# A change to a kernel

A Trainium2 kernel in raw Bass. Each change is traced through the code before it is run; then its result is given, and at the end why.

## The inputs

From the reference program:

~~~python
kernel_name = 'mk_seq_preln_d1_jaxref_r4_45c061'
~~~

The reference program's inputs, by name, type and shape:

~~~text
L0_attn_x: float32 [4, 512, 512]
L0_attn_Wq: float32 [512, 512]
L0_attn_Wk: float32 [512, 512]
L0_attn_Wv: float32 [512, 512]
L0_attn_Wo: float32 [512, 512]
L0_attn_Wg1: float32 [512, 32]
L0_attn_Wg2: float32 [32, 512]
L0_attn_norm_weight: float32 [512]
L0_ffn_gate_W_packed: int32 [4096, 256]
L0_ffn_gate_scales: float32 [4096, 16]
L0_ffn_up_W_packed: int32 [4096, 256]
L0_ffn_up_scales: float32 [4096, 16]
L0_ffn_down_W_packed: int32 [512, 2048]
L0_ffn_down_scales: float32 [512, 128]
~~~

## The kernel

This version passes the check below. Parts that the changes do not touch are left out, as marked.

~~~python
from contextlib import ExitStack
import numpy as np
import concourse.bass as bass
from concourse import mybir
from concourse.alu_op_type import AluOpType as ALU
ACT = mybir.ActivationFunctionType
F32 = mybir.dt.float32
F32R = mybir.dt.float32r
F16 = mybir.dt.float16
I32 = mybir.dt.int32
P = 128
BATCH, SEQ, EMBED = 4, 512, 512
HEADS, HD = 16, 32
MLP = 4096
KT = EMBED // P
CHUNKS = SEQ // P
TILES = BATCH * CHUNKS
QB = 4
BLK = 256
BLOCKS = MLP // BLK
UNITS = 3
PAIRS = 2 * BLOCKS
ROWS = TILES // 2
OPS = 7
# ... lines 25 to 27 left out
LN_EPS, RMS_EPS = 1e-5, 1e-6
RSQRT_SEED = 1597463007.0
GATE, UP, DOWN = range(UNITS)
# ... lines 31 to 33 left out
UNIT_BITS, UNIT_SCALE, UNIT_PARTS = (5, 7, 9), (6, 8, 10), (7, 9, 11)
# ... lines 35 to 54 left out
def build(nc, x, wq, wk, wv, wo, wg1, wg2, norm_w, packed, scales,
          rot, mask, decay_q, decay_k, lam_c, ident, out):
    ctx = ExitStack()
    with ctx:
        def sb(name, shape, dt=F32, scope=ctx):
            return scope.enter_context(nc.sbuf_tensor(name, shape, dt))
        def sem(name):
            return ctx.enter_context(nc.semaphore(name))
# ... lines 63 to 82 left out
        wuh = sb("wuh", [P, 2, OPS, P], F32R)
        wul = sb("wul", [P, 2, OPS, P], F32R)
        wdh = sb("wdh", [P, 2, 512], F32R)
        wdl = sb("wdl", [P, 2, 512], F32R)
        with ExitStack() as att:
            xn = sb("xn", [P, 512], F32, att)
            xth = sb("xth", [P, KT, P], F32R, att)
            sq = sb("sq", [P, 512], F32, att)
            oth = sb("oth", [P, KT, P], F32R, att)
            wo_h = sb("wo_h", [P, KT, 512], F32R, att)
            wo_l = sb("wo_l", [P, KT, 512], F32R, att)
            xg = sb("xg", [P, 512], F32, att)
            tg = sb("tg", [P, 512], F32, att)
            rb = sb("rb", [P, 2, 512], F32, att)
            qa = sb("qa", [P, 2, 512], F32, att)
            xtl = sb("xtl", [P, KT, P], F32R, att)
            kd = sb("kd", [P, 512], F32, att)
            g1s = sb("g1s", [P, KT, 4, HD], F32R, att)
            g2s = sb("g2s", [P, 512], F32R, att)
            g4 = sb("g4", [P, P], F32R, att)
            g4h = sb("g4h", [P, P], F32R, att)
            rotT = sb("rotT", [P, 2, CHUNKS, HD], F32, att)
            qr = sb("qr", [P, 2, 512], F32, att)
            dqT = sb("dqT", [P, KT, P], F32, att)
            qT = sb("qT", [P, KT, P], F32, att)
            kT = sb("kT", [P, KT, P], F32, att)
            maskT = sb("maskT", [P, QB, 512], F32, att)
            vs = sb("vs", [P, 2, 512], F32, att)
            qdT = sb("qdT", [P, KT, P], F32, att)
            st = sb("st", [P, KT, HD], F32, att)
            pr = sb("pr", [P, QB, 512], F32, att)
            otl = sb("otl", [P, KT, P], F32R, att)
            nw = sb("nw", [P, KT], F32, att)
            dkT = sb("dkT", [P, HEADS], F32, att)
            lamT = sb("lamT", [P, KT], F32, att)
            ms = sb("ms", [P, HEADS], F32, att)
            rr = sb("rr", [P, HEADS], F32, att)
            g1_in = pr[:, 1, 0:KT * HD].rearrange("p (k d) -> p k d", k=KT)
            g2_in = pr[:, 0, :]
        hx = [sb(f"hx{n}", [P, 512]) for n in range(4)]
        hh = [sb(f"hh{n}", [P, 512], F32R) for n in range(4)]
        hl = [sb(f"hl{n}", [P, 512], F32R) for n in range(4)]
        cxa = sb("cxa", [P, 512])
        cxb = sb("cxb", [P, 512])
        xoh1 = sb("xoh1", [P, OPS, 2, 512], F32R)
# ... lines 128 to 138 left out
        def x1_group(k):
            return X1_ORDER[k // 4], 2 * (k % 4), min(2, OPS - 2 * (k % 4)), x_stage[k // 4]
        bank = [ctx.enter_context(nc.psum_tensor(f"bank{n}", [P, 512], F32)) for n in range(8)]
        BQ, BK, BS, BV, BO = bank[0], bank[1], bank[2:6], bank[6], bank[7]
        GA, GB, GC = bank[0], bank[1], bank[6]
        UA, UB, UC = bank[2], bank[3], bank[4]
        BY = [bank[5], bank[7]]
        BY_LAST = [bank[n] for n in (5, 7, 0, 1, 6, 3, 5, 7)]
        BX = [bank[n] for n in X1_BANKS]
# ... lines 148 to 166 left out
        s_r1 = sem("s_r1")
        s_r2 = sem("s_r2")
        s_st0 = sem("s_st0")
        xn_done = sem("xn_done")
        xt_ps, xt_hi, xt_lo = sem("xt_ps"), sem("xt_hi"), sem("xt_lo")
        qk_ps, g1_ps, v_ps, gate_ps = sem("qk_ps"), sem("g1_ps"), sem("v_ps"), sem("gate_ps")
        g_hi, g_lo = sem("g_hi"), sem("g_lo")
        qk_silu = sem("qk_silu")
        v_sb, gate_tanh = sem("v_sb"), sem("gate_tanh")
        rope_a, rope_b, rope_c = sem("rope_a"), sem("rope_b"), sem("rope_c")
        kd_done = sem("kd_done")
        qkt_ps, qt_sb, kt_sb, qd_sb = sem("qkt_ps"), sem("qt_sb"), sem("kt_sb"), sem("qd_sb")
        score_ps, prob_sb = sem("score_ps"), sem("prob_sb")
        inter_ps, o_ps, kv_ps = sem("inter_ps"), sem("o_ps"), sem("kv_ps")
        oT_sb, ob_ps = sem("oT_sb"), sem("ob_ps")
        st_scaled, st_done = sem("st_scaled"), sem("st_done")
        xg_done, sq_done, ms_done, on_done = (sem("xg_done"), sem("sq_done"), sem("ms_done"),
                                              sem("on_done"))
        ot_ps, ot_hi, ot_lo, wo_ps = sem("ot_ps"), sem("ot_hi"), sem("ot_lo"), sem("wo_ps")
# ... lines 186 to 190 left out
        x1t_ps, x1t_hi, x1t_lo = sem("x1t_ps"), sem("x1t_hi"), sem("x1t_lo")
# ... lines 192 to 198 left out
        NT = 11
        def batches(eng, body, passage):
            for b in range(BATCH):
                for c in range(CHUNKS - 2 * (b == BATCH - 1)):
                    body(b, c)
            passage()
        def near_end(b, c, ahead):
            return isinstance(b, int) and b * CHUNKS + c + ahead >= TILES
        def at_start(b, c):
            return isinstance(b, int) and b == 0 and c == 0
        def wait(eng, signal, count):
            if not isinstance(count, int) or count > 0:
                eng.wait_ge(signal, count)
        def kvs(b, c):
            return b * (CHUNKS - 1) + c
# ... lines 214 to 218 left out
            def load_x(b):
                sp.dma_start(acc[:, 4 * b:4 * b + 4, :], xv[:, 4 * b:4 * b + 4, :]
                             ).then_inc(s_x[b], 16)
            def load_w(n, slot):
                for h in range(2):
                    sp.dma_start(w_in[:, slot, 1024 * h:1024 * h + 1024]
                                 .rearrange("p (k n) -> p k n", k=2),
                                 w_view[n][:, 2 * h:2 * h + 2, :]).then_inc(s_w[n][h], 16)
# ... lines 227 to 245 left out
            def load_unit(q, u):
                k = q * UNITS + u
                wait(sp, dq_bits, 5 * k)
                sp.dma_start(pk, packed[bass.ds(k, 1), :, :].rearrange("a p w -> p (a w)")
                             ).then_inc(s_pk, 16)
                wait(sp, dq_f, k)
                src = scales[bass.ds(k, 1), :, :].rearrange("a r w -> (a r) w")
                sp.dma_start(sc, src.unsqueeze(1).broadcast_to([8, 16, 512])
                             ).then_inc(s_sc, 16)
# ... lines 255 to 266 left out
        def _(act):
            A = nc.scalar.activation
            act.dma_start(idt[:], ident).then_inc(s_id, 16)
            act.dma_start(g1_in, wg1.rearrange("(k p) n -> p k n", p=P)).then_inc(s_g1, 16)
            def weight_hi(n, slot, h):
                act.wait_ge(s_w[n][h], 16)
                A(w_hi[n][:, 2 * h:2 * h + 2, :],
                  w_in[:, slot, 1024 * h:1024 * h + 1024].rearrange("p (k n) -> p k n", k=2),
                  ACT.Copy).then_inc(s_whi, 1)
            def wo_hi():
                act.wait_ge(s_nw, 16)
                for h in range(2):
                    act.wait_ge(s_w[3][h], 16)
                for k in range(KT):
                    A(w_hi[3][:, k, :], w_in[:, 0, 512 * k:512 * k + 512], ACT.Copy,
                      scale=nw[:, k:k + 1]).then_inc(s_whi, 1)
            def norm1(t, ln):
                act.wait_ge(s_r1, ln)
                act.wait_ge(xt_ps, t)
                A(xn[:], acc[:, bass.ds(t, 1), :].rearrange("p a d -> p (a d)"), ACT.Identity,
                  bias=nm1[:, bass.ds(t, 1)], scale=r1[:, bass.ds(t, 1)]).then_inc(xn_done, 1)
            def xt_hi_(t):
                act.wait_ge(xt_ps, t + 1)
                if t == 1:
                    A(oth[:], BO[:].rearrange("p (k t) -> p k t", k=KT), ACT.Copy
                      ).then_inc(xt_hi, 1)
                    return
                if t == 2:
                    act.wait_ge(v_ps, 1)
                    A(xth[:], BO[:].rearrange("p (k t) -> p k t", k=KT), ACT.Copy
                      ).then_inc(xt_hi, 1)
                    return
                act.wait_ge(v_ps, t)
                A(xth[:], BV[:].rearrange("p (k t) -> p k t", k=KT), ACT.Copy).then_inc(xt_hi, 1)
            def gate_low(t):
                act.wait_ge(g1_ps, t + 1)
                act.wait_ge(gate_ps, t)
                A(g4h[96:128, :], BS[3][96:128, 0:P], ACT.Copy)
                A(g4[0:96, :], BS[3][0:96, 0:P], ACT.Copy).then_inc(g_hi, 1)
            def silu_qk(t):
                act.wait_ge(qk_ps, t + 1)
                if not (isinstance(t, int) and t == 0):
                    act.wait_ge(rope_c, t)
                A(qa[:, 0, :], BQ[:], ACT.Silu)
                A(qa[:, 1, :], BK[:], ACT.Silu).then_inc(qk_silu, 1)
            def v_copy(t, par):
                act.wait_ge(v_ps, t + 1)
                if not (isinstance(t, int) and t < 2):
                    act.wait_ge(o_ps, t - 1)
                A(vs[:, par, :], BV[:], ACT.Copy).then_inc(v_sb, 1)
            def tanh_gate(t):
                act.wait_ge(gate_ps, t + 1)
                act.wait_ge(xg_done, t)
                A(tg[:], BS[3][:], ACT.Tanh, scale=0.5).then_inc(gate_tanh, 1)
            def ot_copy(t):
                act.wait_ge(o_ps, t + 1)
                act.wait_ge(on_done, t)
                A(xg[:], BO[:], ACT.Copy).then_inc(oT_sb, 1)
            def square(t):
                act.wait_ge(xg_done, t + 1)
                act.wait_ge(ot_ps, t)
                A(sq[:], xg[:], ACT.Square).then_inc(sq_done, 1)
            def ot_hi_(t):
                act.wait_ge(ot_ps, t + 1)
                act.wait_ge(wo_ps, t)
                A(oth[:], BO[:].rearrange("p (k t) -> p k t", k=KT), ACT.Copy).then_inc(ot_hi, 1)
            def wide_hi(k, n, dst, piece):
                act.wait_ge(s_sum, 4 * n + 4)
                A(dst[:, piece, :, :], ws[:, piece, :, :], ACT.Copy).then_inc(dq_hi, 1)
            def down_hi(k, piece):
                act.wait_ge(dq_f, k + 1)
                A(wdh[:, piece, :].rearrange("p (s m) -> p s m", s=4), ws[:, piece, 0:4, :],
                  ACT.Copy).then_inc(dq_hi, 1)
            act.wait_ge(s_id, 16)
            A(tg[:, 0:1], idt[:, 0:1], ACT.Silu)
# ... lines 342 to 347 left out
            norm1(1, 1)
            weight_hi(2, 2, 0)
            act.wait_ge(s_g1, 16)
            A(g1s[:], g1_in.unsqueeze(2).broadcast_to([P, KT, 4, HD]), ACT.Copy).then_inc(s_ghi, 1)
            weight_hi(2, 2, 1)
            silu_qk(0)
            xt_hi_(1)
            gate_low(0)
            act.wait_ge(s_g2, 16)
            A(g2s[:], g2_in, ACT.Copy).then_inc(s_ghi, 1)
            v_copy(0, 0)
            tanh_gate(0)
            def x1t_hi_(g):
                i, op, n, _ = x1_group(g)
                p, j = i // 4, i % 4
                act.wait_ge(x1t_ps, g + 1)
                A(xoh[p][:, op:op + n, :, P * j:P * j + P],
                  BX[g][:, 0:2 * n * P].rearrange("p (o a t) -> p o a t", o=n, a=2), ACT.Copy
                  ).then_inc(x1t_hi, 1)
            def qk_copies(t):
                act.wait_ge(qkt_ps, t + 1)
                act.wait_ge(score_ps, QB * t)
                A(qT[:], BS[0][:].rearrange("p (k t) -> p k t", k=KT), ACT.Copy).then_inc(qt_sb, 1)
                A(kT[:], BS[1][:].rearrange("p (k t) -> p k t", k=KT), ACT.Copy).then_inc(kt_sb, 1)
            def tile(b, c):
                t = CHUNKS * b + c
                if not at_start(b, c):
                    tanh_gate(t)
                qk_copies(t)
                if at_start(b, c):
                    norm1(2, 2)
                silu_qk(t + 1)
                gate_low(t + 1)
                if at_start(b, c):
                    xt_hi_(2)
                v_copy(t + 1, (c + 1) % 2)
                if not at_start(b, c):
                    ot_hi_(t - 1)
                    xt_hi_(t + 2)
                if not near_end(b, c, 3) and t != 1:
                    norm1(t + 3, 2 if t == 0 else 3 if t < 5 else 4 if t < 9 else 5)
                if t == 0:
# ... lines 390 to 401 left out
            def copy(dst, src, signal):
                A(dst, src[:], ACT.Copy).then_inc(signal, 1)
            def gelu_of(n, src):
                A(hx[n][:], src[:], ACT.Gelu_apprx_tanh).then_inc(h_gelu[n], 1)
            def high_of(n, pair):
                act.wait_ge(h_prod[n], pair + 1)
                A(hh[n][:], hx[n][:], ACT.Copy).then_inc(h_hi[n], 1)
            def x1(first, last):
                for g in range(first, last + 1):
                    x1t_hi_(g)
            def passage():
                s, t = TILES - 2, TILES - 1
                tanh_gate(s)
                qk_copies(s)
                silu_qk(t)
                gate_low(t)
                ot_hi_(s - 1)
                v_copy(t, t % 2)
                x1(0, 2)
                ot_copy(s)
                x1(3, 5)
                square(s)
# ... lines 424 to 465 left out
            def pair(q, p):
                P_ = 2 * q + p
# ... lines 468 to 522 left out
        def _(dve):
            V = nc.vector
            def newton(steps, v, n, r, base, scale, eps):
                vv, tt = nt_v[:, 0:n], nt_t[:, 0:n]
                k = [0]
                def done(ins):
                    k[0] += 1
                    ins.then_inc(steps, 1)
                    dve.wait_ge(steps, base + k[0])
                done(V.tensor_scalar(vv, v, scale, eps, ALU.mult, ALU.add))
# ... lines 533 to 541 left out
            def stats(first, last):
                for t in range(first, last):
                    V.bn_stats(bst1[:, t, :], acc[:, t, :]).then_inc(s_bn1, 1)
            def stats_r(first, last, turn):
                for t in range(first, last):
                    dve.wait_ge(s_bn1, t + 1)
                    V.bn_aggr(ln1[:, t, :], bst1[:, t, :]).then_inc(s_ln1, 1)
                dve.wait_ge(s_ln1, last)
                rows = slice(first, last)
                newton(s_ntl, ln1[:, rows, 1], last - first, r1[:, rows], NT * turn, 1.0, LN_EPS)
                for t in range(first, last, CHUNKS):
                    rows = slice(t, min(t + CHUNKS, last))
                    V.scalar_tensor_tensor(out=nm1[:, rows], in0=ln1[:, rows, 0], scalar=-1.0,
                                           in1=r1[:, rows], op0=ALU.mult, op1=ALU.mult
                                           ).then_inc(s_r1, 1)
            def weight_lo(n, slot, h):
                dve.wait_ge(s_whi, 2 * n + h + 1)
                V.tensor_tensor(w_lo[n][:, 2 * h:2 * h + 2, :],
                                w_in[:, slot, 1024 * h:1024 * h + 1024]
                                .rearrange("p (k n) -> p k n", k=2),
                                w_hi[n][:, 2 * h:2 * h + 2, :].bitcast(F32),
                                ALU.subtract).then_inc(s_wlo, 1)
            def wo_lo():
                dve.wait_ge(s_nw, 16)
                for k in range(KT):
                    dve.wait_ge(s_whi, 6 + k + 1)
                    V.scalar_tensor_tensor(out=w_lo[3][:, k, :],
                                           in0=w_in[:, 0, 512 * k:512 * k + 512],
                                           scalar=nw[:, k:k + 1], in1=w_hi[3][:, k, :].bitcast(F32),
                                           op0=ALU.mult, op1=ALU.subtract).then_inc(s_wlo, 1)
            def xt_lo_(t):
                dve.wait_ge(xt_hi, t + 1)
                if t == 1:
                    V.tensor_tensor(otl[:], BO[:].rearrange("p (k t) -> p k t", k=KT),
                                    oth[:].bitcast(F32), ALU.subtract).then_inc(xt_lo, 1)
                    return
                if t == 2:
                    V.tensor_tensor(xtl[:], BO[:].rearrange("p (k t) -> p k t", k=KT),
                                    xth[:].bitcast(F32), ALU.subtract).then_inc(xt_lo, 1)
                    return
                V.tensor_tensor(xtl[:], BV[:].rearrange("p (k t) -> p k t", k=KT),
                                xth[:].bitcast(F32), ALU.subtract).then_inc(xt_lo, 1)
            def gate_low(t):
                dve.wait_ge(g_hi, t + 1)
                V.tensor_tensor(g4[96:128, :], BS[3][96:128, 0:P], g4h[96:128, :].bitcast(F32),
                                ALU.subtract).then_inc(g_lo, 1)
            def gated(t):
                dve.wait_ge(ob_ps, t + 1)
                dve.wait_ge(gate_tanh, t + 1)
                dve.wait_ge(on_done, t)
                V.scalar_tensor_tensor(out=xg[:], in0=tg[:], scalar=1.0, in1=BS[2][:],
                                       op0=ALU.add, op1=ALU.mult).then_inc(xg_done, 1)
            def normed(t):
                dve.wait_ge(sq_done, t + 1)
                V.tensor_reduce(ms[:], sq[:].rearrange("p (h d) -> p h d", d=HD),
                                mybir.AxisListType.X, ALU.add).then_inc(ms_done, 1)
                dve.wait_ge(ms_done, t + 1)
                newton(s_nt, ms[:], HEADS, rr[:], NT * t, 1.0 / HD, 4 * RMS_EPS)
                V.tensor_tensor(sq[:].rearrange("p (h d) -> p h d", d=HD),
                                xg[:].rearrange("p (h d) -> p h d", d=HD),
                                rr[:].unsqueeze(2).broadcast_to([P, HEADS, HD]),
                                ALU.mult).then_inc(on_done, 1)
            def ot_lo_(t):
                dve.wait_ge(ot_hi, t + 1)
                V.tensor_tensor(otl[:], BO[:].rearrange("p (k t) -> p k t", k=KT),
                                oth[:].bitcast(F32), ALU.subtract).then_inc(ot_lo, 1)
            def add_x1(t):
                dve.wait_ge(wo_ps, t + 1)
                row = acc[:, bass.ds(t, 1), :].rearrange("p a d -> p (a d)")
                wo = BS[2] if t == TILES - 1 else BS[1] if t >= TILES - 3 else BK
                V.tensor_tensor(row, row, wo[:], ALU.add).then_inc(x1_done, 1)
                dve.wait_ge(x1_done, t + 1)
                V.bn_stats(bst1[:, bass.ds(t, 1), :].rearrange("p a d -> p (a d)"), row
                           ).then_inc(bst_done, 1)
# ... lines 616 to 631 left out
            def unit_scale(k):
                dve.wait_ge(dq_bits, 5 * k + 5)
                dve.wait_ge(s_sc, 16 * k + 16)
                wait(dve, dq_lo, 2 * k)
                V.scalar_tensor_tensor(out=ws[:, :, 0:4, :].rearrange("p a s m -> p a (s m)"),
                                       in0=nib.bitcast(F16).rearrange("p (w a) -> p a w", a=2),
                                       scalar=16384.0,
                                       in1=sc.unsqueeze(1).broadcast_to([P, 2, 512]),
                                       op0=ALU.mult, op1=ALU.mult).then_inc(dq_f, 1)
            def stats2(n):
                first, last = LN2_ROWS[n], LN2_ROWS[n + 1]
                rows = slice(first, last)
                dve.wait_ge(bst_done, last)
                for t in range(first, last):
                    V.bn_aggr(ln2[:, t, :], bst1[:, t, :]).then_inc(ln2_done, 1)
                dve.wait_ge(ln2_done, last)
                newton(s_ntl, ln2[:, rows, 1], last - first, r2[:, rows], NT * (4 + n), 1.0,
                       LN_EPS)
                V.scalar_tensor_tensor(out=nm2[:, rows], in0=ln2[:, rows, 0], scalar=-1.0,
                                       in1=r2[:, rows], op0=ALU.mult, op1=ALU.mult
                                       ).then_inc(s_r2, 1)
            def rope_of(b, c, t, ct):
                flat = "p a (h d) -> p (a h) d"
                dve.wait_ge(qk_silu, t + 1)
                dve.wait_ge(qkt_ps, t)
                if b is not None:
                    dve.wait_ge(kd_done, kvs(b, min(c + 1, CHUNKS - 1)))
                V.tensor_tensor(qr[:].rearrange(flat, d=HD), qa[:].rearrange(flat, d=HD),
                                rotT[:, 0, ct, :].unsqueeze(1).broadcast_to([P, 2 * HEADS, HD]),
                                ALU.mult).then_inc(rope_a, 1)
# ... lines 662 to 670 left out
            weight_lo(2, 2, 0)
            dve.wait_ge(s_ghi, 1)
            V.tensor_tensor(g1s[:, :, 2, :], g1_in, g1s[:, :, 2, :].bitcast(F32),
                            ALU.subtract).then_inc(s_glo, 1)
            weight_lo(2, 2, 1)
            dve.wait_ge(s_rot, 16)
            rope_of(None, 0, 0, 0)
            xt_lo_(1)
            gate_low(0)
            dve.wait_ge(s_x[0], 16)
            stats(2, 4)
            dve.wait_ge(s_ghi, 2)
            V.tensor_tensor(g2s[32:64, :], g2_in[32:64, :], g2s[32:64, :].bitcast(F32),
                            ALU.subtract).then_inc(s_glo, 1)
            stats_r(2, 4, 1)
            dve.wait_ge(s_x[1], 16)
            stats(4, 8)
            dve.wait_ge(s_tab, 16 * 4)
            def decayed_q(t):
                dve.wait_ge(qt_sb, t + 1)
                dve.wait_ge(o_ps, t)
                V.tensor_tensor(qdT[:], BS[0][:].rearrange("p (k t) -> p k t", k=KT), dqT[:],
                                ALU.mult).then_inc(qd_sb, 1)
            def masked(t):
                for r in range(QB):
                    dve.wait_ge(score_ps, QB * t + r + 1)
                    V.tensor_tensor(pr[:, r, :], BS[r][:], maskT[:, r, :],
                                    ALU.mult).then_inc(prob_sb, 1)
            def state(b, c, src):
                dve.wait_ge(kv_ps, kvs(b, c) + 1)
                if c:
                    dve.wait_ge(st_scaled, b * (CHUNKS - 2) + c)
                else:
                    dve.wait_ge(inter_ps, b * (CHUNKS - 1))
                kv = src[:, 0:KT * HD].rearrange("p (g d) -> p g d", g=KT)
                if c:
                    V.tensor_tensor(st[:], st[:], kv, ALU.add).then_inc(st_done, 1)
                else:
                    V.tensor_copy(st[:], kv).then_inc(st_done, 1)
            def x1t_lo_(g):
                i, op, n, _ = x1_group(g)
                p, j = i // 4, i % 4
                dve.wait_ge(x1t_hi, g + 1)
                if g == 2:
                    dve.wait_ge(x1t_ps, 4)
                if g == 19:
                    dve.wait_ge(wo_ps, TILES)
                part = (slice(None), slice(op, op + n), slice(None), slice(P * j, P * j + P))
                V.tensor_tensor(xol[p][part],
                                BX[g][:, 0:2 * n * P].rearrange("p (o a t) -> p o a t", o=n, a=2),
                                xoh[p][part].bitcast(F32), ALU.subtract).then_inc(x1t_lo, 1)
            def tile(b, c):
                t = CHUNKS * b + c
                if not at_start(b, c):
                    normed(t - 1)
                decayed_q(t)
                gate_low(t + 1)
                if at_start(b, c):
                    xt_lo_(2)
                rope_of(b, c, t + 1, (c + 1) % CHUNKS)
                if not at_start(b, c):
                    ot_lo_(t - 1)
                masked(t)
                if not at_start(b, c):
                    xt_lo_(t + 2)
                    add_x1(t - 1)
# ... lines 737 to 759 left out
            def add_y(pair, rows, j):
                dve.wait_ge(y_ps, ROWS * pair + j + 1)
                row = acc[:, ROWS * rows + j, :]
                V.tensor_tensor(row, row, BY[j % 2][:], ALU.add).then_inc(y_add, 1)
            def add_y_last(j):
                dve.wait_ge(y_ps, ROWS * (PAIRS - 1) + j + 1)
                row = acc[:, ROWS + j, :]
                V.tensor_tensor(row, row, BY_LAST[j][:], ALU.add).then_inc(y_add, 1)
            def total(dst, a, b, signal):
                V.tensor_tensor(dst, a[:], b, ALU.add).then_inc(signal, 1)
            def prod(n, src, pair):
                dve.wait_ge(h_gelu[n], pair + 1)
                V.tensor_tensor(hx[n][:], hx[n][:], src[:], ALU.mult).then_inc(h_prod[n], 1)
            def low_of(n, pair):
                dve.wait_ge(h_hi[n], pair + 1)
                V.tensor_tensor(hl[n][:], hx[n][:], hh[n][:].bitcast(F32), ALU.subtract
                                ).then_inc(h_lo[n], 1)
            def up_22(pair):
                dve.wait_ge(u_copy, 3 * pair + 3)
                dve.wait_ge(u_ps, 7 * pair + 5)
                total(cxa[:], UC, cxa[:], u_sum)
                dve.wait_ge(u_sum, 3 * pair + 2)
                prod(C22, cxa, pair)
            def up_21(pair):
                dve.wait_ge(u_ps, 7 * pair + 6)
                prod(C21, UA, pair)
            def up_12(pair):
                dve.wait_ge(u_ps, 7 * pair + 7)
                total(UC[:], UC, cxb[:], u_sum)
            def x1(first, last):
                for g in range(first, last + 1):
                    x1t_lo_(g)
            def passage():
                s, t = TILES - 2, TILES - 1
                normed(s - 1)
                decayed_q(s)
                gate_low(t)
                ot_lo_(s - 1)
                rope_of(BATCH - 1, s % CHUNKS, t, t % CHUNKS)
                masked(s)
                x1(0, 3)
                gated(s)
                x1(4, 5)
# ... lines 803 to 845 left out
            def pair(q, p):
                P_ = 2 * q + p
                ready = isinstance(q, int) and q == 0
                last = isinstance(q, int) and q == BLOCKS - 1
                def y(j):
                    add_y(P_ - 1, 1 - p, j)
# ... lines 852 to 922 left out
            def decay_k_(b, c, t):
                pool.wait_ge(rope_c, t + 1)
                pool.wait_ge(kv_ps, kvs(b, c))
                nc.gpsimd.tensor_tensor(kd[:].rearrange("p (h d) -> p h d", d=HD),
                                        qr[:, 1, :].rearrange("p (h d) -> p h d", d=HD),
                                        dkT[:].unsqueeze(2).broadcast_to([P, HEADS, HD]),
                                        ALU.mult).then_inc(kd_done, 1)
            def scaled(b, c):
                pool.wait_ge(inter_ps, kvs(b, c))
                pool.wait_ge(st_done, kvs(b, c))
                nc.gpsimd.tensor_tensor(st[:], st[:], lamT[:].unsqueeze(2)
                                        .broadcast_to([P, KT, HD]), ALU.mult
                                        ).then_inc(st_scaled, 1)
            def part(op):
                return ws[:, :, op, :]
# ... lines 938 to 950 left out
            def wide_lo(k, hi, lo, pieces=(0, 1)):
                for piece in pieces:
                    pool.wait_ge(dq_hi, 2 * k + piece + 1)
                    nc.gpsimd.tensor_tensor(lo[:, piece, :, :], ws[:, piece, :, :],
                                            hi[:, piece, :, :].bitcast(F32), ALU.subtract
                                            ).then_inc(dq_lo, 1)
            def down_lo(k, pieces=(0, 1)):
                for piece in pieces:
                    pool.wait_ge(dq_hi, 2 * k + piece + 1)
                    nc.gpsimd.tensor_tensor(wdl[:, piece, :].rearrange("p (s m) -> p s m", s=4),
                                            ws[:, piece, 0:4, :],
                                            wdh[:, piece, :].bitcast(F32)
                                            .rearrange("p (s m) -> p s m", s=4), ALU.subtract
                                            ).then_inc(dq_lo, 1)
# ... lines 965 to 972 left out
                def x(op):
                    return src[:, 256 * op:256 * op + 256]
                def half(t, h):
                    return acc[:, t, 256 * h:256 * h + 256].rearrange("p (m n) -> p n m", n=2)
# ... lines 977 to 993 left out
            def unit_lo(t, piece):
                if t == UNIT_PARTS[GATE]:
                    wide_lo(GATE, wgh, wgl, (piece,))
                if t == UNIT_PARTS[UP]:
                    wide_lo(UP, wuh, wul, (piece,))
                if t == UNIT_PARTS[DOWN]:
                    down_lo(DOWN, (piece,))
# ... lines 1001 to 1015 left out
            def passage():
                rope_b_(TILES - 1, CHUNKS - 1)
                scaled(BATCH - 1, CHUNKS - 2)
                for n in range(2, 8):
                    x1_sums(n)
            batches(pool, tile, passage)
            def pair(q, p):
                ready = isinstance(q, int) and q == 0
                last = isinstance(q, int) and q == BLOCKS - 1
                if p == 1 and not ready:
                    down_lo(3 * q + DOWN)
                if p == 1 and not last:
                    unit_sums(3 * q + 3 + GATE, 2 * q + 2 + GATE)
                    wide_lo(3 * q + 3 + GATE, wgh, wgl)
                if p == 0 and not ready:
                    unit_sums(3 * q + UP, 2 * q + UP)
                    wide_lo(3 * q + UP, wuh, wul)
            blocks(pool, pair)
        @block.tensor
        def _(pe):
            def split3(dst, ws, xs, start, stop):
                (w_h, w_l), (x_h, x_l) = ws, xs
                pe.matmul(dst, w_h, x_h, start=start, stop=False)
                pe.matmul(dst, w_h, x_l, start=False, stop=False)
                return pe.matmul(dst, w_l, x_h, start=False, stop=stop)
            def project(dst, n, halves=None, x=(xth, xtl)):
                for k in range(KT):
                    if halves and k in (0, 2):
                        pe.wait_ge(halves[0], halves[1] + k // 2)
                    ins = split3(dst[:], (x[0][:, k, :], x[1][:, k, :]),
                                 (w_hi[n][:, k, :], w_lo[n][:, k, :]), k == 0, k == KT - 1)
                return ins
            def transposes(dst, src):
                for k in range(KT):
                    ins = pe.transpose(dst[:, P * k:P * k + P], src[:, P * k:P * k + P], idt[:])
                return ins
            def x_transpose(t):
                pe.wait_ge(xn_done, t + 1)
                if isinstance(t, int) and t == 1:
                    transposes(BO, xn).then_inc(xt_ps, 1)
                    return
                if isinstance(t, int) and t == 2:
                    pe.wait_ge(xt_lo, 2)
                    transposes(BO, xn).then_inc(xt_ps, 1)
                    return
                pe.wait_ge(v_sb, t)
                transposes(BV, xn).then_inc(xt_ps, 1)
            def qk_transpose(t):
                pe.wait_ge(rope_c, t + 1)
                transposes(BS[0], qr[:, 0, :])
                transposes(BS[1], qr[:, 1, :]).then_inc(qkt_ps, 1)
            def q_ready(t):
                pe.wait_ge(xt_hi, t + 1)
                pe.wait_ge(xt_lo, t + 1)
                pe.wait_ge(qk_silu, t)
            def q_part(k, x=(xth, xtl)):
                split3(BQ[:], (x[0][:, k, :], x[1][:, k, :]), (w_hi[0][:, k, :], w_lo[0][:, k, :]),
                       k == 0, k == KT - 1)
            def x_of(t):
                return (oth, otl) if t == 1 else (xth, xtl)
            def k_project(t):
                pe.wait_ge(qk_silu, t)
                if not (isinstance(t, int) and t < 3):
                    pe.wait_ge(x1_done, t - 2)
                first = isinstance(t, int) and t == 0
                project(BK, 1, (s_wlo, 3) if first else None, x_of(t)).then_inc(qk_ps, 1)
            def gate1(t):
                pe.wait_ge(gate_tanh, t)
                xh, xl = x_of(t)
                for k in range(KT):
                    g1 = g1s[:, k, :, :].rearrange("p r d -> p (r d)")
                    pe.matmul(BS[3][:, 0:P], g1, xh[:, k, :], start=(k == 0), stop=False)
                    ins = pe.matmul(BS[3][:, 0:P], g1, xl[:, k, :], start=False,
                                    stop=(k == KT - 1))
                ins.then_inc(g1_ps, 1)
            def v_project(t):
                first = isinstance(t, int) and t == 0
                project(BV, 2, (s_wlo, 5) if first else None, x_of(t)).then_inc(v_ps, 1)
            def gate2(t):
                pe.wait_ge(g_lo, t + 1)
                pe.wait_ge(prob_sb, QB * t)
                pe.matmul(BS[3][:], g4[:], g2s[:], start=True, stop=True).then_inc(gate_ps, 1)
            def o_transpose(t):
                pe.wait_ge(on_done, t + 1)
                transposes(BO, sq).then_inc(ot_ps, 1)
            def o_ready(t):
                pe.wait_ge(ot_lo, t + 1)
                if not (isinstance(t, int) and t == 0):
                    pe.wait_ge(x1_done, t)
            def o_part(k, dst):
                ins = split3(dst[:], (oth[:, k, :], otl[:, k, :]),
                             (w_hi[3][:, k, :], w_lo[3][:, k, :]), k == 0, k == KT - 1)
                if k == KT - 1:
                    ins.then_inc(wo_ps, 1)
            def scores(g):
                for r in range(QB):
                    ins = pe.matmul(BS[r][:, P * g:P * g + P], kT[32 * r:32 * r + 32, g, :],
                                    qT[32 * r:32 * r + 32, g, :], start=True, stop=True)
                    if g == KT - 1:
                        ins.then_inc(score_ps, 1)
            def inter():
                for g in range(KT):
                    for r in range(QB):
                        rows = slice(HD * r, HD * r + HD)
                        ins = pe.matmul(BO[rows, P * g:P * g + P], st[rows, g, :], qdT[rows, g, :],
                                        start=(g == 0), stop=False, skip_group_check=True)
                ins.then_inc(inter_ps, 1)
            def intra(t, c):
                pe.wait_ge(prob_sb, QB * t + QB)
                for g in range(KT):
                    for r in range(QB):
                        h = QB * g + r
                        ins = pe.matmul(BO[HD * r:HD * r + HD, P * g:P * g + P],
                                        vs[:, c % 2, HD * h:HD * h + HD],
                                        pr[:, r, P * g:P * g + P],
                                        start=(c == 0 and g == 0), stop=(g == KT - 1),
                                        skip_group_check=True)
                ins.then_inc(o_ps, 1)
            def kv_product(b, c, dst):
                pe.wait_ge(kd_done, kvs(b, c) + 1)
                for g in range(KT):
                    for r in range(QB):
                        head = slice(HD * (QB * g + r), HD * (QB * g + r) + HD)
                        ins = pe.matmul(dst[HD * r:HD * r + HD, HD * g:HD * g + HD], kd[:, head],
                                        vs[:, c % 2, head], start=True, stop=True)
                ins.then_inc(kv_ps, 1)
            def o_back(t):
                pe.wait_ge(oT_sb, t + 1)
                for k in range(KT):
                    ins = pe.transpose(BS[2][:, P * k:P * k + P], xg[:, P * k:P * k + P], idt[:])
                ins.then_inc(ob_ps, 1)
            def x1(first, last):
                for g in range(first, last + 1):
                    i, op, n, src = x1_group(g)
                    same = [k for k in range(g) if X1_BANKS[k] == X1_BANKS[g]]
                    pe.wait_ge(xs_done, 8 * (g // 4) + (4, 5, 7, 8)[g % 4])
                    if same:
                        pe.wait_ge(x1t_lo, same[-1] + 1)
                    for k in range(2 * n):
                        ins = pe.transpose(BX[g][:, P * k:P * k + P],
                                           src[:, 256 * op + P * k:256 * op + P * k + P], idt[:])
                    ins.then_inc(x1t_ps, 1)
            def product(dst, w, slot, p, op, start, signal):
                for a in range(2):
                    w_h, w_l = w[0][:, a, slot, :], w[1][:, a, slot, :]
                    x_h, x_l = xoh[p][:, op, a, :], xol[p][:, op, a, :]
                    pe.matmul(dst[:], w_h, x_h, start=start and a == 0, stop=False,
                              skip_group_check=True)
                    pe.matmul(dst[:], w_h, x_l, start=False, stop=False, skip_group_check=True)
                    ins = pe.matmul(dst[:], w_l, x_h, start=False, stop=a == 1,
                                    skip_group_check=True)
                ins.then_inc(signal, 1)
            def gate(dst, slot, p, op, start):
                product(dst, (wgh, wgl), slot, p, op, start, g_ps)
            def up(dst, slot, p, op, start):
                product(dst, (wuh, wul), slot, p, op, start, u_ps)
            def cleared(n):
                for _ in range(n):
                    pe.matmul(BV[:], qdT[:, 0, :], qdT[:].rearrange("p k t -> p (k t)"),
                              start=True, stop=True)
# ... lines 1176 to 1199 left out
            def tile(b, c):
# ... lines 1201 to 1212 left out
                    o_transpose(t - 1)
                pe.wait_ge(qt_sb, t + 1)
                pe.wait_ge(kt_sb, t + 1)
                pe.wait_ge(qd_sb, t + 1)
                if not at_start(b, c):
                    pe.wait_ge(xg_done, t)
                pe.wait_ge(g_lo, t + 2)
                for g in range(KT):
                    scores(g)
                if not at_start(b, c):
                    x_transpose(t + 2)
                if at_start(b, c):
                    q_ready(2)
# ... lines 1226 to 1238 left out
                if c < CHUNKS - 1:
                    pe.wait_ge(v_sb, t + 2)
                    pe.wait_ge(xt_lo, t + 3)
                    kv_product(b, c, BV)
                if at_start(b, c):
# ... lines 1244 to 1254 left out
            def passage():
# ... lines 1256 to 1261 left out
                pe.wait_ge(st_done, kvs(b, c - 1))
                v_project(t)
                pe.wait_ge(qt_sb, s + 1)
                pe.wait_ge(kt_sb, s + 1)
                pe.wait_ge(qd_sb, s + 1)
                pe.wait_ge(xg_done, s)
                pe.wait_ge(g_lo, t + 1)
                for g in range(KT):
                    scores(g)
                pe.wait_ge(qk_silu, t + 1)
                x1(0, 0)
                pe.wait_ge(ot_lo, s)
                inter()
                pe.wait_ge(v_sb, t + 1)
# ... lines 1276 to 1300 left out
                x1(13, 13)
                pe.wait_ge(ot_lo, t)
                inter()
                x1(14, 15)
# ... lines 1305 to 1322 left out
                gate(GA, S3, 0, T3, False)
                pe.wait_ge(ot_lo, t + 1)
                pe.wait_ge(xg_done, t + 1)
                for k in range(KT):
# ... lines 1327 to 1358 left out
            def down(pair, p, j, dst, order=(0, 1), halves=(True, True)):
                n = j // 4
                for r in order:
                    if not halves[order.index(r)]:
                        continue
                    h = ((C11, C12), (C21, C22))[r][n]
                    ins = split3(dst[:], (hh[h][:, P * (j % 4):P * (j % 4) + P],
                                          hl[h][:, P * (j % 4):P * (j % 4) + P]),
                                 (wdh[:, r, :], wdl[:, r, :]), r == order[0], r == order[1])
                if halves[1]:
                    ins.then_inc(y_ps, 1)
            def pair(q, p):
                P_ = 2 * q + p
                ready = isinstance(q, int) and q == 0
                def rows(*js):
                    for j in js:
                        if j == 0:
                            if p == 1:
                                pe.wait_ge(dq_lo, 6 * q + 6)
                            pe.wait_ge(h_lo[C11], P_)
                            pe.wait_ge(h_lo[C21], P_)
                        if j == 4:
                            pe.wait_ge(h_lo[C12], P_)
                            pe.wait_ge(h_lo[C22], P_)
                        wait(pe, y_add, 8 * P_ - 8 + j - 1)
                        down(P_ - 1, 1 - p, j, BY[j % 2])
                def up_21(pair, p_):
                    pe.wait_ge(u_copy, 3 * pair + 3)
                    up(UA, A22, p_, T4, False)
                def up_12(pair, p_):
                    pe.wait_ge(u_sum, 3 * pair + 2)
                    up(UC, S4, p_, B22, False)
# ... lines 1391 to 1453 left out
def blocks(eng, pair):
    pair(0, 1)
    with eng.Fori(1, BLOCKS - 1) as q:
        pair(q, 0)
        pair(q, 1)
    pair(BLOCKS - 1, 0)
    pair(BLOCKS - 1, 1)
def lay_out(inputs):
    def wide(w, last):
        return w.reshape(BLOCKS, P, 2, 2, last).transpose(0, 4, 3, 2, 1).reshape(BLOCKS, last, 512)
# ... lines 1464 to 1474 left out
def kernel(**inputs):
# ... lines 1476 to 1481 left out
    args = {n: nc.dram_tensor(n + "_dram", a.shape, mybir.dt.from_np(a.dtype),
                              kind="ExternalInput").ap() for n, a in arrays.items()}
    out = nc.dram_tensor("out_dram", (BATCH, SEQ, EMBED), F32, kind="ExternalOutput").ap()
# ... lines 1485 to 1488 left out
~~~

## The check

Each version is built for the chip and then run in the instruction-level simulator with its race detector on. The run must end, and the outputs must be finite and agree with the reference within bounds. A version can fail by a data race, a semaphore race, a deadlock, NaN or inf, wrong values, a read of memory that it has not written, or a refusal by the build. The simulator fills memory that was never written with NaN and refuses most reads of bytes that still belong to an earlier tile.

## Change 1, to the kernel above

~~~diff
--- before.py
+++ after.py
@@ -86,16 +86,15 @@
         wdl = sb("wdl", [P, 2, 512], F32R)
         with ExitStack() as att:
             xn = sb("xn", [P, 512], F32, att)
-            xth = sb("xth", [P, KT, P], F32R, att)
+            xt = sb("xt", [P, 2, KT, P], F32R, att)
             sq = sb("sq", [P, 512], F32, att)
-            oth = sb("oth", [P, KT, P], F32R, att)
+            ot = sb("ot", [P, 2, KT, P], F32R, att)
             wo_h = sb("wo_h", [P, KT, 512], F32R, att)
             wo_l = sb("wo_l", [P, KT, 512], F32R, att)
             xg = sb("xg", [P, 512], F32, att)
             tg = sb("tg", [P, 512], F32, att)
             rb = sb("rb", [P, 2, 512], F32, att)
             qa = sb("qa", [P, 2, 512], F32, att)
-            xtl = sb("xtl", [P, KT, P], F32R, att)
             kd = sb("kd", [P, 512], F32, att)
             g1s = sb("g1s", [P, KT, 4, HD], F32R, att)
             g2s = sb("g2s", [P, 512], F32R, att)
@@ -111,12 +110,14 @@
             qdT = sb("qdT", [P, KT, P], F32, att)
             st = sb("st", [P, KT, HD], F32, att)
             pr = sb("pr", [P, QB, 512], F32, att)
-            otl = sb("otl", [P, KT, P], F32R, att)
             nw = sb("nw", [P, KT], F32, att)
             dkT = sb("dkT", [P, HEADS], F32, att)
             lamT = sb("lamT", [P, KT], F32, att)
             ms = sb("ms", [P, HEADS], F32, att)
             rr = sb("rr", [P, HEADS], F32, att)
+            gs = sb("gs", [P, 2, P], F32, att)
+            xth, xtl = xt[:, 0, :, :], xt[:, 1, :, :]
+            oth, otl = ot[:, 0, :, :], ot[:, 1, :, :]
             g1_in = pr[:, 1, 0:KT * HD].rearrange("p (k d) -> p k d", k=KT)
             g2_in = pr[:, 0, :]
         hx = [sb(f"hx{n}", [P, 512]) for n in range(4)]
@@ -170,6 +171,7 @@
         xn_done = sem("xn_done")
         xt_ps, xt_hi, xt_lo = sem("xt_ps"), sem("xt_hi"), sem("xt_lo")
         qk_ps, g1_ps, v_ps, gate_ps = sem("qk_ps"), sem("g1_ps"), sem("v_ps"), sem("gate_ps")
+        g1_sb, gate_sum = sem("g1_sb"), sem("gate_sum")
         g_hi, g_lo = sem("g_hi"), sem("g_lo")
         qk_silu = sem("qk_silu")
         v_sb, gate_tanh = sem("v_sb"), sem("gate_tanh")
@@ -288,21 +290,25 @@
             def xt_hi_(t):
                 act.wait_ge(xt_ps, t + 1)
                 if t == 1:
-                    A(oth[:], BO[:].rearrange("p (k t) -> p k t", k=KT), ACT.Copy
+                    A(oth, BO[:].rearrange("p (k t) -> p k t", k=KT), ACT.Copy
                       ).then_inc(xt_hi, 1)
                     return
                 if t == 2:
                     act.wait_ge(v_ps, 1)
-                    A(xth[:], BO[:].rearrange("p (k t) -> p k t", k=KT), ACT.Copy
+                    A(xth, BO[:].rearrange("p (k t) -> p k t", k=KT), ACT.Copy
                       ).then_inc(xt_hi, 1)
                     return
                 act.wait_ge(v_ps, t)
-                A(xth[:], BV[:].rearrange("p (k t) -> p k t", k=KT), ACT.Copy).then_inc(xt_hi, 1)
+                A(xth, BV[:].rearrange("p (k t) -> p k t", k=KT), ACT.Copy).then_inc(xt_hi, 1)
             def gate_low(t):
+                act.wait_ge(gate_sum, t + 1)
+                act.wait_ge(gate_ps, t)
+                A(g4h[96:128, :], gs[96:128, 1, :], ACT.Copy)
+                A(g4[0:96, :], gs[0:96, 1, :], ACT.Copy).then_inc(g_hi, 1)
+            def gate_copy(t):
                 act.wait_ge(g1_ps, t + 1)
-                act.wait_ge(gate_ps, t)
-                A(g4h[96:128, :], BS[3][96:128, 0:P], ACT.Copy)
-                A(g4[0:96, :], BS[3][0:96, 0:P], ACT.Copy).then_inc(g_hi, 1)
+                act.wait_ge(gate_sum, t)
+                A(gs[:, 0, :], BS[3][:, 0:P], ACT.Copy).then_inc(g1_sb, 1)
             def silu_qk(t):
                 act.wait_ge(qk_ps, t + 1)
                 if not (isinstance(t, int) and t == 0):
@@ -329,7 +335,7 @@
             def ot_hi_(t):
                 act.wait_ge(ot_ps, t + 1)
                 act.wait_ge(wo_ps, t)
-                A(oth[:], BO[:].rearrange("p (k t) -> p k t", k=KT), ACT.Copy).then_inc(ot_hi, 1)
+                A(oth, BO[:].rearrange("p (k t) -> p k t", k=KT), ACT.Copy).then_inc(ot_hi, 1)
             def wide_hi(k, n, dst, piece):
                 act.wait_ge(s_sum, 4 * n + 4)
                 A(dst[:, piece, :, :], ws[:, piece, :, :], ACT.Copy).then_inc(dq_hi, 1)
@@ -351,6 +357,7 @@
             A(g1s[:], g1_in.unsqueeze(2).broadcast_to([P, KT, 4, HD]), ACT.Copy).then_inc(s_ghi, 1)
             weight_hi(2, 2, 1)
             silu_qk(0)
+            gate_copy(0)
             xt_hi_(1)
             gate_low(0)
             act.wait_ge(s_g2, 16)
@@ -377,9 +384,10 @@
                 if at_start(b, c):
                     norm1(2, 2)
                 silu_qk(t + 1)
-                gate_low(t + 1)
+                gate_copy(t + 1)
                 if at_start(b, c):
                     xt_hi_(2)
+                gate_low(t + 1)
                 v_copy(t + 1, (c + 1) % 2)
                 if not at_start(b, c):
                     ot_hi_(t - 1)
@@ -414,6 +422,7 @@
                 tanh_gate(s)
                 qk_copies(s)
                 silu_qk(t)
+                gate_copy(t)
                 gate_low(t)
                 ot_hi_(s - 1)
                 v_copy(t, t % 2)
@@ -572,18 +581,23 @@
             def xt_lo_(t):
                 dve.wait_ge(xt_hi, t + 1)
                 if t == 1:
-                    V.tensor_tensor(otl[:], BO[:].rearrange("p (k t) -> p k t", k=KT),
-                                    oth[:].bitcast(F32), ALU.subtract).then_inc(xt_lo, 1)
+                    V.tensor_tensor(otl, BO[:].rearrange("p (k t) -> p k t", k=KT),
+                                    oth.bitcast(F32), ALU.subtract).then_inc(xt_lo, 1)
                     return
                 if t == 2:
-                    V.tensor_tensor(xtl[:], BO[:].rearrange("p (k t) -> p k t", k=KT),
-                                    xth[:].bitcast(F32), ALU.subtract).then_inc(xt_lo, 1)
+                    V.tensor_tensor(xtl, BO[:].rearrange("p (k t) -> p k t", k=KT),
+                                    xth.bitcast(F32), ALU.subtract).then_inc(xt_lo, 1)
                     return
-                V.tensor_tensor(xtl[:], BV[:].rearrange("p (k t) -> p k t", k=KT),
-                                xth[:].bitcast(F32), ALU.subtract).then_inc(xt_lo, 1)
+                V.tensor_tensor(xtl, BV[:].rearrange("p (k t) -> p k t", k=KT),
+                                xth.bitcast(F32), ALU.subtract).then_inc(xt_lo, 1)
+            def sum_gate(t):
+                dve.wait_ge(g1_sb, t + 1)
+                dve.wait_ge(g_hi, t)
+                V.tensor_tensor(gs[:, 1, :], gs[:, 0, :], BS[3][:, P:2 * P], ALU.add
+                                ).then_inc(gate_sum, 1)
             def gate_low(t):
                 dve.wait_ge(g_hi, t + 1)
-                V.tensor_tensor(g4[96:128, :], BS[3][96:128, 0:P], g4h[96:128, :].bitcast(F32),
+                V.tensor_tensor(g4[96:128, :], gs[96:128, 1, :], g4h[96:128, :].bitcast(F32),
                                 ALU.subtract).then_inc(g_lo, 1)
             def gated(t):
                 dve.wait_ge(ob_ps, t + 1)
@@ -603,8 +617,8 @@
                                 ALU.mult).then_inc(on_done, 1)
             def ot_lo_(t):
                 dve.wait_ge(ot_hi, t + 1)
-                V.tensor_tensor(otl[:], BO[:].rearrange("p (k t) -> p k t", k=KT),
-                                oth[:].bitcast(F32), ALU.subtract).then_inc(ot_lo, 1)
+                V.tensor_tensor(otl, BO[:].rearrange("p (k t) -> p k t", k=KT),
+                                oth.bitcast(F32), ALU.subtract).then_inc(ot_lo, 1)
             def add_x1(t):
                 dve.wait_ge(wo_ps, t + 1)
                 row = acc[:, bass.ds(t, 1), :].rearrange("p a d -> p (a d)")
@@ -674,6 +688,7 @@
                             ALU.subtract).then_inc(s_glo, 1)
             weight_lo(2, 2, 1)
             dve.wait_ge(s_rot, 16)
+            sum_gate(0)
             rope_of(None, 0, 0, 0)
             xt_lo_(1)
             gate_low(0)
@@ -724,9 +739,10 @@
                 if not at_start(b, c):
                     normed(t - 1)
                 decayed_q(t)
-                gate_low(t + 1)
+                sum_gate(t + 1)
                 if at_start(b, c):
                     xt_lo_(2)
+                gate_low(t + 1)
                 rope_of(b, c, t + 1, (c + 1) % CHUNKS)
                 if not at_start(b, c):
                     ot_lo_(t - 1)
@@ -793,6 +809,7 @@
                 s, t = TILES - 2, TILES - 1
                 normed(s - 1)
                 decayed_q(s)
+                sum_gate(t)
                 gate_low(t)
                 ot_lo_(s - 1)
                 rope_of(BATCH - 1, s % CHUNKS, t, t % CHUNKS)
@@ -1081,12 +1098,11 @@
                 project(BK, 1, (s_wlo, 3) if first else None, x_of(t)).then_inc(qk_ps, 1)
             def gate1(t):
                 pe.wait_ge(gate_tanh, t)
-                xh, xl = x_of(t)
+                x = ot if isinstance(t, int) and t == 1 else xt
                 for k in range(KT):
-                    g1 = g1s[:, k, :, :].rearrange("p r d -> p (r d)")
-                    pe.matmul(BS[3][:, 0:P], g1, xh[:, k, :], start=(k == 0), stop=False)
-                    ins = pe.matmul(BS[3][:, 0:P], g1, xl[:, k, :], start=False,
-                                    stop=(k == KT - 1))
+                    ins = pe.matmul(BS[3][:, 0:2 * P].rearrange("p (a t) -> p a t", a=2),
+                                    g1s[:, k, :, :].rearrange("p r d -> p (r d)"), x[:, :, k, :],
+                                    start=(k == 0), stop=(k == KT - 1))
                 ins.then_inc(g1_ps, 1)
             def v_project(t):
                 first = isinstance(t, int) and t == 0
@@ -1216,7 +1232,7 @@
                 pe.wait_ge(qd_sb, t + 1)
                 if not at_start(b, c):
                     pe.wait_ge(xg_done, t)
-                pe.wait_ge(g_lo, t + 2)
+                pe.wait_ge(gate_sum, t + 2)
                 for g in range(KT):
                     scores(g)
                 if not at_start(b, c):
@@ -1265,7 +1281,7 @@
                 pe.wait_ge(kt_sb, s + 1)
                 pe.wait_ge(qd_sb, s + 1)
                 pe.wait_ge(xg_done, s)
-                pe.wait_ge(g_lo, t + 1)
+                pe.wait_ge(gate_sum, t + 1)
                 for g in range(KT):
                     scores(g)
                 pe.wait_ge(qk_silu, t + 1)
~~~

### Trace

1. The diff in order.
 - Attention scope: `xth`/`xtl` become halves of `xt` (4 KiB per partition), and `oth`/`otl` halves of `ot` (4 KiB). `gs` (1 KiB) is appended. Every later tensor of the scope can move.
 - New semaphores `g1_sb` and `gate_sum`.
 - ACT: `xt_hi_` and `ot_hi_` take APs. `gate_copy` copies `BS[3][:, 0:P]` to `gs[:, 0]`. `gate_low` reads `gs[:, 1]`. Call order changes in the prologue, `tile` and `passage`.
 - DVE: `sum_gate` writes `gs[:, 1]` from `gs[:, 0]` plus `BS[3][:, P:2P]`. `gate_low` reads `gs`. Calls move.
 - PE: `gate1` issues 4 matmuls of 256 columns instead of 8 of 128. The waits before `scores` go from `g_lo` to `gate_sum`.

2. Is the new `gate1` legal and equal in value? The moving operand `x[:, :, k, :]` has partitions in dim 0, then steps of 512 and 1 elements, all inside the 1024-element row of `xt`. The output is 256 fp32 columns, half of one bank. `start=(k == 0)` clears the bank once, and k=1..3 accumulate. Columns 0:128 hold g1·xh and columns 128:256 hold g1·xl; `ALU.add` gives the old sum. `sum_gate` has one PSUM input and one SBUF input, which VectorE may take. The two inputs of DVE `gate_low` both start at partition 96, so no quadrant mismatch arises.

3. Are the `gs` bytes and the bank ordered? For t=0, `g1_ps`=1 lets ACT copy, `g1_sb`=1 lets DVE add, `gate_sum`=1 lets ACT make `g4h`/`g4`, and `g_hi`=1 lets DVE write the low rows. For t=1, `gate_copy` waits `gate_sum` ≥ 1 before overwriting `gs[:, 0]`; `sum_gate` waits `g_hi` ≥ 1 before overwriting `gs[:, 1]`. DVE's own earlier read of `gs[96:128, 1]` precedes `g_lo`=1, hence `gate2(0)`, `gate_tanh`=1, `gate1(1)` and `g1_sb`=2. For each tile, ACT's `gate_copy` and DVE's `sum_gate` never read BS[3] together, because `sum_gate` waits for `g1_sb`.

4. Does dropping `g_lo` before `scores` expose BS[3]? In tile 0 `scores` waits `gate_sum` ≥ 2, reached only after both BS[3] reads of t=1. The gate values are then in SBUF. `gate2` still waits `g_lo`, so `g4` is covered. In the last trip `passage` waits `gate_sum` ≥ 16, and `sum_gate(15)` supplies 16.

5. Can the moved calls deadlock? In tile(0,0) ACT runs `gate_copy(1)`, `xt_hi_(2)`, `gate_low(1)`; DVE runs `sum_gate(1)`, `xt_lo_(2)`, `gate_low(1)`: matching order. PE's `q_ready(2)` follows `scores`, so `x_transpose(2)` must stand earlier, and it needs only `xn_done` 3 and `xt_lo` 2. In the prologue `sum_gate(0)` now precedes `rope_of`; the PE prologue is not printed, so its place relative to `gate1(0)` stays unseen.

6. What does the re-layout move? `hx`, `hh`, `hl`, `cxa`, `cxb` and `xoh1` are allocated after `with ExitStack() as att` has closed, so they reuse its bytes. Counting KiB from the scope's start, with consecutive allocation:
 - Before: xn 0-2, xth 2-4, sq 4-6, oth 6-8, wo_h 8-16, wo_l 16-24, xg 24-26, tg 26-28, rb 28-32, and so on to pr 70.5-78.5 and otl 78.5-80.5.
 - Overlay: hx 0-8, hh 8-16, hl 16-24, cxa 24-26, cxb 26-28, xoh1 28-56 (7·2·512·4 = 28 KiB).
 - After: xn 0-2, xt 2-6, sq 6-8, ot 8-12, wo_h 12-20, wo_l 20-28, xg 28-30, tg 30-32, rb 32-36.
 So `xg` and `tg`, formerly under `cxa`/`cxb`, now lie under op 0 of `xoh1`.

7. When is `xoh1` written? `x1t_hi_(g)` writes `xoh[p][:, op:op + n, :, P*j:P*j+P]` with p = i // 4. With rows taken in rising order (X1_ORDER itself is unprinted), group 16 is i=4, p=1, j=0, op 0-1. Its op-0 bytes are 28-28.5 and 30-30.5, which are now columns 0:128 of `xg` and of `tg`.

8. Could group 16 come only after the last tile is finished with `xg`? `x1t_lo_` contains `if g == 19: dve.wait_ge(wo_ps, TILES)`. If the low half of p=1 follows `xoh1` at 56-84, group 19 (op 6, j=0) writes 80-80.5, the tail of the old `otl`, while op 5 writes 76-76.5 and 78-78.5 and just misses it. That fits the single wait exactly. It also means the groups around 16-19 are issued before the output projection of tile 15 is complete, since otherwise the wait would be needless.

9. Does a printed line order `x1t_hi_(16)` after the last reads of `xg`/`tg`? Its only wait is `x1t_ps` ≥ 17. PE's `x1` waits `xs_done` and `x1t_lo` for bank reuse, neither tied to `xg_done` 16 or `on_done` 16. For tile 15, ACT's `ot_copy` writes `xg`, PE's `o_back` reads it, DVE's `gated` reads `tg` and rewrites `xg`, then `square` and `normed` read `xg`. The printed passage for tile 14 interleaves `x1(0, 2)`, `ot_copy(s)`, `x1(3, 5)`, `square(s)`; PE is already at `x1(14, 15)` right after the `inter()` of tile 15. Groups 16 onward then fall in that tile's norm chain. The Trainium skill's overview says engines are parallel and meet only through semaphores; nothing printed closes this pair.

10. Other shifts. `wo_l` now reaches 24-28 under `cxa`/`cxb`, and `ot` lies under `hh`; their first overlay writes are in partly unprinted code. The removed `otl` leaves `pr` at 72.5-80.5 and `gs` just past 80.7, which group 19's j=0 bytes miss. The tail of the ACT, DVE and PE `passage` bodies is left out, so the exact place of group 16 is inferred.

11. Weighing. The gate arithmetic and its handshakes hold. The allocation shift puts `xg`/`tg` under `xoh1`, whose early high-half writes appear to overlap the last tile's gate and norm without a semaphore. The old layout kept exactly the tensors of that tail in the first 28 KiB. The detector would meet this unordered overlap before any value comparison. The residual doubt is the unprinted group order. The forecast is a data race on SBUF.

Verdict before the run: it fails with a data race (chance of passing: 30 in 100).

### Result

The version failed with a data race.

~~~text
RaceCondition: Single-core race (core 0)
WRITE(xg) without proper synchronization with prior op READ(xoh1) which is DVE instruction #575, but this WRITE is only synchronized with DVE instructions through #571.
Prior Instruction I-2415 : DVE TensorTensor wait:S[x1t_hi]>=17 out=[dt.float32r@xol1_set:[[7168, 128], [512, 4], [1, 128]]] in=[dt.float32@bank5_set:[[512, 128], [1, 512]], dt.float32@xoh1_set:[[7168, 128], [512, 4], [1, 128]]] op=AluOpType.subtract  update:S[x1t_lo]++1
Current Instruction I-814 : ACT Activation wait:S[on_done]>=15 out=[dt.float32@xg_set:[[512, 128], [1, 512]]] in=[dt.float32@bank7_set:[[512, 128], [1, 512]], 0, 1, 0] func=ActivationFunctionType.Copy  update:S[oT_sb]++1
~~~

## Trying a fix

Steps 6 to 9 found this. The current WRITE is `ot_copy(15)` (`on_done` >= 15); the prior READ is `x1t_lo_(16)` (`x1t_hi` >= 17), DVE #575 against a covered #571. The repair must return `xg` and `tg` to 24-28 KiB, with both halves of `ot` below them.

~~~diff
--- before.py
+++ after.py
@@ -87,5 +87,4 @@
         with ExitStack() as att:
             xn = sb("xn", [P, 512], F32, att)
-            xt = sb("xt", [P, 2, KT, P], F32R, att)
             sq = sb("sq", [P, 512], F32, att)
             ot = sb("ot", [P, 2, KT, P], F32R, att)
@@ -96,5 +95,5 @@
             rb = sb("rb", [P, 2, 512], F32, att)
             qa = sb("qa", [P, 2, 512], F32, att)
-            kd = sb("kd", [P, 512], F32, att)
+            xt = sb("xt", [P, 2, KT, P], F32R, att)
             g1s = sb("g1s", [P, KT, 4, HD], F32R, att)
             g2s = sb("g2s", [P, 512], F32R, att)
@@ -111,4 +110,5 @@
             st = sb("st", [P, KT, HD], F32, att)
             pr = sb("pr", [P, QB, 512], F32, att)
+            kd = sb("kd", [P, 512], F32, att)
             nw = sb("nw", [P, KT], F32, att)
             dkT = sb("dkT", [P, HEADS], F32, att)
~~~

`sq` takes 2-4 KiB, `ot` 4-8, `wo_h` 8-16, `wo_l` 16-24, `xg` and `tg` 24-28, and `xt` 36-40. `kd` takes the old `otl` bytes at 78.5-80.5, so all from `g1s` to `pr` keeps its old place and the total is unchanged. The new risk is `hx[1]` over `sq` and `hx[2]` over the high half of `ot`: their first gelu writes, in left-out code, likely follow the last output projection. Chance of passing: 85 in 100.

The patched version passed the check.

The run confirms that the patched layout has no race that the detector sees and gives right values; it was not run on a chip. The patch cures the fault, adds no wait and keeps all of the change. That `hx[1]` and `hx[2]` are written late enough was a guess at left-out lines, which the pass supports. The try says that `xg` and `tg` must return to 24-28 KiB with both halves of `ot` "below them"; the reported race needs only `xg` and `tg` off `xoh1`, and the kernel before the change had `otl` at 78.5-80.5. By the same offsets the try left more new overlaps out of its risk, among them: `hx[3]` now lies over the low half of `ot`, and `xoh1` over `xth` at 36-38. That these are ordered also rests on left-out lines and on the pass. No move was tested alone.

## Why change 1 failed

The rule, from code and message: where tensors share bytes by reuse of a closed scope, the old tensor's last access to each shared byte must be ordered before the new tensor's first access to it. Here `ot_copy(15)` still writes `xg` after `xoh1` is in use, and no wait orders that write against the read in `x1t_lo_(16)`. Before the change the placement protected these lines: `xg` lay under `cxa`, outside `xoh1`.

A chip would be harmed too, beyond the timing: the read needed `x1t_hi_(16)` finished, and the Trainium skill's PSUM page calls ScalarE's queue strict FIFO, so `ot_copy(15)` overwrites high halves already stored in `xoh1`. A wait that only put `ot_copy(15)` after the read would quiet this message and still lose that data. Chip: not run.

The trace in hindsight. The forecast was right. Steps 6 and 7 decided it: `xg` at 28-30 under op 0 of `xoh1`, group 16. Step 11 is false in one sentence: "The old layout kept exactly the tensors of that tail in the first 28 KiB"; `otl`, which step 6 itself puts at 78.5-80.5, and `ms` and `rr` after it, are used there and lie outside. Steps 8 and 9 inferred the time of group 16 from the `g == 19` wait and the printed lines of `passage`, the `passage` tails being left out. The message confirms that it is early and shows group 16's high copy already done before `ot_copy(15)`, so ahead of the chain in which step 9 puts it ("Groups 16 onward then fall in that tile's norm chain"): the late `xg` write falls on finished `xoh1` data. The assumed j in step 7 is not shown, but `xg` covers every j of op 0, first half. Step 10's doubts about `wo_l` and `ot` in the failing layout stay unsettled; the patched version returns `wo_l` to 16-24 and puts `ot` at 4-8.

To carry over. When a change resizes or reorders tensors in a scope whose bytes are reused by later tensors, recompute the offsets of both sets in bytes and, for each new overlap, look for the wait or explicit drain, or the chain of waits, that orders the old tensor's last access to each shared byte before the new tensor's first access to it.
